# A change to a kernel

A Trainium2 kernel in Tile. Each change is traced through the code before it is run; then its result is given, and at the end why.

## The inputs

From the reference program:

~~~python
kernel_name = 'mk_adj_resnorm_d2_adj_1024_f61994'
def setup_inputs(seed: int = 0):
    np.random.seed(seed)
    _w = jnp.asarray
    def _rec_inputs():
        import jax
        import jax.numpy as jnp
        _gk = jax.random.key(seed)
        x = -0.0002928 + 1 * jax.random.normal(jax.random.fold_in(_gk, 1), (2708, 1024), jnp.float32)
        _w = (1.0 + jnp.arange(2708, dtype=jnp.float32)) ** -0.5
        _w = _w / _w.mean()
        _pij = jnp.clip(0.0014771 * _w[:, None] * _w[None, :], 0.0, 1.0)
        _a = jax.random.uniform(jax.random.fold_in(_gk, 2), (2708, 2708)) < _pij
        _af = _a.astype(jnp.float32)
        adj = _af
        return x, adj
    x, adj = _rec_inputs()
    def _L0_gnn_setup():
        import jax, jax.numpy as jnp
        import numpy as np
        import math
        SENT_DIM = 1024
        N_SENT = 4096
        key = jax.random.key(seed)
        ks = jax.random.split(key, 8)
        D = SENT_DIM
        s = 1.0 / math.sqrt(D)
        return {'sent_embed': jax.random.normal(ks[0], (N_SENT, D), dtype=jnp.float32), 'adj_tensor': jax.random.randint(ks[1], (N_SENT, N_SENT), 0, 2).astype(jnp.float32), 'W_q': jax.random.uniform(ks[2], (D, D), jnp.float32, -s, s), 'b_q': jax.random.uniform(ks[3], (D,), jnp.float32, -s, s), 'W_k': jax.random.uniform(ks[4], (D, D), jnp.float32, -s, s), 'b_k': jax.random.uniform(ks[5], (D,), jnp.float32, -s, s), 'W_v': jax.random.uniform(ks[6], (D, D), jnp.float32, -s, s), 'b_v': jax.random.uniform(ks[7], (D,), jnp.float32, -s, s)}
    _L0_gnn_all = _L0_gnn_setup()
    _L0_gnn_in = {k: v for k, v in _L0_gnn_all.items() if k in ('W_q', 'b_q', 'W_k', 'b_k', 'W_v', 'b_v', )}
    del _L0_gnn_all
    def _L1_gnn_setup():
        import jax, jax.numpy as jnp
        import numpy as np
        N = 8192
        IN_FEATURES = 1024
        OUT_FEATURES = 1024
        key = jax.random.key(seed)
        k_x, k_adj, k_w, k_b = jax.random.split(key, 4)
        x = jax.random.normal(k_x, (N, IN_FEATURES), dtype=jnp.float32)
        adj = jax.random.uniform(k_adj, (N, N), dtype=jnp.float32)
        stdv = 1.0 / np.sqrt(OUT_FEATURES)
        weight = jax.random.uniform(k_w, (IN_FEATURES, OUT_FEATURES), dtype=jnp.float32, minval=-stdv, maxval=stdv)
        bias = jax.random.uniform(k_b, (OUT_FEATURES,), dtype=jnp.float32, minval=-stdv, maxval=stdv)
        return {'x': x, 'adj': adj, 'weight': weight, 'bias': bias}
    _L1_gnn_all = _L1_gnn_setup()
    _L1_gnn_in = {k: v for k, v in _L1_gnn_all.items() if k in ('weight', 'bias', )}
    del _L1_gnn_all
    return {
        "x": x,
        "adj": adj,
        "L0_gnn_W_q": _L0_gnn_in["W_q"],
        "L0_gnn_b_q": _L0_gnn_in["b_q"],
        "L0_gnn_W_k": _L0_gnn_in["W_k"],
        "L0_gnn_b_k": _L0_gnn_in["b_k"],
        "L0_gnn_W_v": _L0_gnn_in["W_v"],
        "L0_gnn_b_v": _L0_gnn_in["b_v"],
        "L1_gnn_weight": _L1_gnn_in["weight"],
        "L1_gnn_bias": _L1_gnn_in["bias"],
    }
~~~

## The kernel

This version passes the check below. Parts that the changes do not touch are left out, as marked.

~~~python
import math
from contextlib import ExitStack
import concourse.bass as bass
import concourse.tile as tile
from concourse import mybir
from concourse._compat import with_exitstack
from concourse.masks import make_identity
F32 = mybir.dt.float32
BF16 = mybir.dt.bfloat16
I32 = mybir.dt.int32
U16 = mybir.dt.uint16
U8 = mybir.dt.uint8
AF = mybir.ActivationFunctionType
ALU = mybir.AluOpType
AX = mybir.AxisListType
PSUM = bass.MemoryType.PSUM
DRAM = bass.MemoryType.DRAM
P = 128
EPS = 1e-5
MASKED = -10000.0
FAR = 1.0e30
HALF = 512
HUB = 32
HUB_SLOTS = 11
HUB_KEYS = 80
FAMILY = 8
SLOTS = [15, 11, 8, 6, 5, 4, 3, 2] + [13, 5, 4, 4, 3, 3, 3, 2, 2, 2, 1, 1, 1, 0]
ALONE = [8]
MIXED = [7]
PIECE = 6
KEYS = 24
RANGES = 6
# ... lines 33 to 39 stand in the diff
def kernel_body(
    ctx: ExitStack,
    tc: tile.TileContext,
    x: bass.AP,
    xT: bass.AP,
    adj: bass.AP,
    adjT: bass.AP,
    wqT: bass.AP,
    wkT: bass.AP,
    wvT: bass.AP,
    bq: bass.AP,
    bk: bass.AP,
    bv: bass.AP,
    w1: bass.AP,
    b1: bass.AP,
    out: bass.AP,
):
    flag = sparse_part(ctx, tc, x, xT, adj, wqT, wkT, wvT, bq, bk, bv, w1, b1, out)
    with tc.If(flag > 0):
        dense_part(tc, x, xT, adj, adjT, wqT, wkT, wvT, bq, bk, bv, w1, b1, out)
def sparse_part(ctx, tc, x, xT, adj, wqT, wkT, wvT, bq, bk, bv, w1, b1, out):
    nc = tc.nc
    N, D = x.shape
    DC = D // P
    NH = D // HALF
    scale = 1.0 / math.sqrt(D)
    NB = (N + P - 1) // P
    assert NB == len(SLOTS)
    rows = [min(P, N - b * P) for b in range(NB)]
    NBP = NB * P
    G = P // HUB
    GW = N // G
    assert GW * G == N
    KW = HUB_KEYS + HUB_SLOTS + 5
    J0 = SLOTS[0]
    YW = D + 4
    URGENT = 2000
    last = [b for b in range(NB) if SLOTS[b] == 0]
    single = [b for b in range(NB) if SLOTS[b] == 1]
    dram = ctx.enter_context(tc.tile_pool(name="scratch", bufs=1, space=DRAM))
    y_ds = [dram.tile([n, YW], F32, name=f"y{f}_d") for f, n in enumerate((FAMILY * P, N - FAMILY * P))]
    x1_d = dram.tile([N, D], F32, name="x1_d")
    tab_ds = [dram.tile([n, REC], I32, name=f"tab{f}_d") for f, n in enumerate((FAMILY * P, NBP - FAMILY * P))]
    keys_d = dram.tile([P * KW, 1], F32, name="keys_d")
    flags = ctx.enter_context(tc.tile_pool(name="flags", bufs=1))
    flag = flags.tile([1, 1], I32, name="flag")
    es = ExitStack()
    with es:
        const = es.enter_context(tc.tile_pool(name="const", bufs=1))
        stat = es.enter_context(tc.tile_pool(name="stat", bufs=4))
        wm_pool = tc.alloc_tile_pool(name="wm", bufs=1, side="right", reuse_waits="tile")
        wv_pool = tc.alloc_tile_pool(name="wv", bufs=1, side="right", reuse_waits="tile")
        wk_pool = tc.alloc_tile_pool(name="wk", bufs=1, side="right")
        p_o = es.enter_context(tc.tile_pool(name="p_o", bufs=4, space=PSUM))
        p_tr = es.enter_context(tc.tile_pool(name="p_tr", bufs=3, space=PSUM))
        p_mm = es.enter_context(tc.tile_pool(name="p_mm", bufs=1, space=PSUM))
        lists = tc.alloc_tile_pool(name="lists", bufs=1)
        la = tc.alloc_tile_pool(name="la", bufs=3)
        wb = tc.alloc_tile_pool(name="wb", bufs=1)
        def load_rows(dst, src, r0, n, queue=nc.sync):
            m = n // 16 * 16
            queue.dma_start(out=dst[:m], in_=src[r0:r0 + m])
            if m < n:
                queue.dma_start(out=dst[m:n], in_=src[r0 + m:r0 + n])
        bq_sb = const.tile([P, DC], F32, name="bq_sb")
        bk_sb = const.tile([P, DC], F32, name="bk_sb")
        nc.sync.dma_start(out=bq_sb, in_=bq)
        nc.sync.dma_start(out=bk_sb, in_=bk)
# ... lines 108 to 121 left out
        tabs = const.tile([P, NB, REC], I32, name="tabs")
        degs = const.tile([P, NB], F32, name="degs")
        valid = const.tile([P, NB, max(SLOTS[1:])], F32, name="valid")
        less = const.tile([P, NB, max(SLOTS[1:])], F32, name="less")
# ... lines 126 to 128 left out
        slot0 = {b: sum(SLOTS[:b]) for b in range(NB)}
        slot0["hub"] = sum(SLOTS)
        scores = const.tile([P, sum(SLOTS) + HUB_SLOTS], F32, name="scores")
        nms = const.tile([P, NB], F32, name="nms")
# ... lines 133 to 139 left out
        own_i = lists.tile([P, NB], I32, name="own_i")
        nc.gpsimd.iota(own_i, pattern=[[P, NB]], base=0, channel_multiplier=1)
        own = lists.tile([P, NB], F32, name="own")
# ... lines 143 to 158 left out
        cnt = lists.tile([P, NB], F32, name="cnt")
        neg = lists.tile([P, NB], F32, name="neg")
        keys = lists.tile([P, NB, KEYS], F32, name="keys")
# ... lines 162 to 166 left out
        def load_adj():
            b = len(loaded)
            if b < NB:
# ... lines 170 to 222 left out
        xs = xa.tile([P, DC, NB], F32, name="xs", bufs=1)
        junka = xa.tile([P, P], F32, name="junka", bufs=1)
        xts = []
        def load_x():
            b = len(xts)
            if b == NB:
# ... lines 229 to 240 left out
        def y_block(b):
            r0, n = b * P, rows[b]
            xt = xts[b]
            if b == NB - 1:
# ... lines 245 to 248 left out
            y_d, o0 = y_ds[b >= FAMILY], r0 - FAMILY * P * (b >= FAMILY)
            if b == NB - 1:
# ... lines 251 to 275 left out
            if b < NB - 1:
# ... lines 277 to 426 left out
        families = [(0, FAMILY), (FAMILY, NB - FAMILY)]
        deg = lists.tile([P, NB], F32, name="deg")
# ... lines 429 to 434 left out
        def sort_begin(f):
            b0, nb = families[f]
            bs = slice(b0, b0 + nb)
            got = lists.tile([P, nb, KEYS], F32, name=f"got{f}")
            nc.vector.tensor_scalar(got, keys[:, bs, :], 0.0, None, op0=ALU.is_gt)
            capn = lists.tile([P, nb], F32, name=f"capn{f}")
            nc.vector.tensor_reduce(capn, got, AX.X, ALU.add)
# ... lines 442 to 515 left out
        for i in range(DC):
            for h in range(NH):
# ... lines 518 to 523 left out
                while done < EARLY * (i * NH + h + 1) // (DC * NH):
                    list_columns()
                    done += 1
                    if done == FAMILY + 1:
                        sort_begin(0)
                if not sorted_ and done > FAMILY + 2:
# ... lines 530 to 540 left out
        for b in range(FAMILY):
            while done < min(NB, EARLY + 2 * (b + 1)):
# ... lines 543 to 547 left out
            if b == FAMILY - DC // 2 - 3:
                wv_q = quarters_of("wv")
            elif FAMILY - DC // 2 - 2 <= b < FAMILY - 2:
                for c in range(2 * (b - FAMILY + DC // 2 + 2), 2 * (b - FAMILY + DC // 2 + 2) + 2):
# ... lines 552 to 555 left out
            if b == FAMILY - 4:
                sort_begin(1)
            if b == FAMILY - 3:
# ... lines 559 to 564 left out
        hp = es.enter_context(tc.tile_pool(name="hub", bufs=1, reuse_waits="tile"))
        wp = es.enter_context(tc.tile_pool(name="work", bufs=2, reuse_waits="tile"))
# ... lines 567 to 576 left out
        c_all = stat.tile([P, NB - 1, YW - D], F32, name="c_all", bufs=1)
        nc.vector.memset(c_all, 0.0)
        def row_constants(f):
            b0, end = families[f][0], min(sum(families[f]), NB - 1)
# ... lines 581 to 591 left out
        def gather_x(src, b):
            xr = wp.tile([P, D], F32, name="xr", bufs=3)
            return gather_at(src, tabs[:rows[b], b, ROW:ROW + 1], rows[b], xr)
        def gather_y(b):
            yg = wp.tile([P, YW], F32, name="yg")
            return gather_at(y_ds[b >= FAMILY][:, :], tabs[:rows[b], b, OFF:OFF + 1], rows[b], yg)
# ... lines 598 to 603 left out
        def flip(r, rT=None):
            rT = wp.tile([P, DC, P], F32, name="rT") if rT is None else rT
            for g in range(DC // 4):
                tr = p_tr.tile([P, 4, P], F32, name="tr")
                for k in range(4):
                    c = g * 4 + k
                    nc.tensor.transpose(tr[:, k, :], r[:, c * P:(c + 1) * P], ident)
                nc.scalar.copy(rT[:, g * 4:g * 4 + 4, :], tr)
            return rT
        def flip_shares(shares, rT=None):
            rT = wp.tile([P, DC, P], F32, name="rT") if rT is None else rT
            for g in range(DC // 4):
                tr = p_tr.tile([P, 4, P], F32, name="tr")
                for k in range(4):
                    c, at = g * 4 + k, 0
                    for r, to in shares:
                        n = to.shape[1]
                        nc.tensor.matmul(tr[:, k, at:at + n], r[:, c * P:(c + 1) * P], to, start=True, stop=True)
                        at += n
                nc.scalar.copy(rT[:, g * 4:g * 4 + 4, :], tr)
            return rT
        def project(rT, w):
            po = []
            for h in range(NH):
                acc = p_o.tile([P, HALF], F32, name="po")
                for c in range(DC):
                    put = nc.tensor.matmul(acc, rT[:, c, :], w[c // 4][h][:, c % 4, :],
# ... lines 631 to 634 left out
        def project_mean(rT, w):
            acc = p_o.tile([P, HALF], F32, name="po")
            with tc.high_priority(URGENT):
                for c in range(DC):
                    for g in range(G):
                        k = g % 2 * D // G
                        nc.tensor.matmul(acc[g * HUB:(g + 1) * HUB, :D // G], rT[:, c, :],
# ... lines 642 to 672 left out
            end = nc.vector.tensor_tensor(nmr[:n], nm[:n], rstd[:n], op=ALU.mult)
            applied.append(nc.scalar.activation(t[:n], t[:n], AF.Identity, bias=nmr[:n], scale=rstd[:n]))
            return end
        def norm_halves(t, stats):
            mv = stat.tile([P, 2], F32, name="mv")
            nc.vector.bn_aggr(out=mv, in_=stats.rearrange("p h e -> p (h e)"))
            lv = stat.tile([P, 1], F32, name="lv")
            nc.scalar.activation(lv, mv[:, 1:2], AF.Ln, bias=eps)
            near = stat.tile([P, 1], F32, name="near")
            nc.scalar.activation(near, lv, AF.Exp, scale=-0.5)
            ve = stat.tile([P, 1], F32, name="ve")
            nc.vector.scalar_tensor_tensor(ve, mv[:, 1:2], EPS, near, op0=ALU.add, op1=ALU.mult)
            nc.vector.tensor_scalar(ve, ve, near, -0.5, op0=ALU.mult, op1=ALU.mult)
            rstd = stat.tile([P, 1], F32, name="rstd")
            nc.vector.scalar_tensor_tensor(rstd, ve, 1.5, near, op0=ALU.add, op1=ALU.mult)
            nmr = stat.tile([P, 1], F32, name="nmr")
            nc.vector.scalar_tensor_tensor(nmr, mv[:, 0:1], -1.0, rstd, op0=ALU.mult, op1=ALU.mult)
            applied.append(nc.scalar.activation(t[:, :HALF], t[:, :HALF], AF.Identity, bias=nmr, scale=rstd))
            nc.vector.tensor_scalar(t[:, HALF:], t[:, HALF:], rstd, nmr, op0=ALU.mult, op1=ALU.add)
        def half_stats():
            return stat.tile([P, NH, nc.vector.BN_STATS_DIM], F32, name="halves", bufs=2)
        def score(yg, xg, s, n):
            nc.vector.scalar_tensor_tensor(junkv[:n], yg[:n, :D], scale, xg[:n], op0=ALU.mult, op1=ALU.mult,
                                           accum_out=s)
        def masked_scores(b, j0, s, yg, less):
            n, m = s.shape
            z = scores[:n, slot0[b] + j0:slot0[b] + j0 + m]
            nc.vector.scalar_tensor_tensor(z, s, yg[:n, D:D + 1], less, op0=ALU.add, op1=ALU.add)
            return z
        def pieces(J):
            parts = -(-J // PIECE)
            return [(J * i // parts, J * (i + 1) // parts) for i in range(parts)]
        def attend(b, got):
            J, n = SLOTS[b], rows[b]
            yg = gather_y(b)
            cut = pieces(J)
            for i, (j0, j1) in enumerate(cut):
                m = j1 - j0
                xg = [gather(x, b, j, n) for j in range(j0, j1)]
                s = stat.tile([P, PIECE], F32, name="s")
                for j in range(m):
                    score(yg, xg[j], s[:n, j:j + 1], n)
                z = masked_scores(b, j0, s[:n, :m], yg, less[:n, b, j0:j1])
                nm = nms[:n, b:b + 1] if len(cut) == 1 else stat.tile([P, 1], F32, name="nm", bufs=6)[:n]
                nc.vector.tensor_reduce(nm, z, AX.X, ALU.max, negate=True)
                if i:
                    both = nms[:n, b:b + 1] if i == len(cut) - 1 else stat.tile([P, 1], F32, name="nm", bufs=6)[:n]
                    nc.vector.tensor_tensor(both, nm, nm_past, op=ALU.min)
                    nm = both
                    turn = stat.tile([P, 1], F32, name="turn")
                    nc.scalar.activation(turn[:n], nm_past, AF.Exp, bias=nm, scale=-1.0)
                den = stat.tile([P, 1], F32, name="den")
                pr = stat.tile([P, PIECE], F32, name="pr")
                nc.scalar.activation(pr[:n, :m], z, AF.Exp, bias=nm, accum_out=den[:n])
                if i:
                    nc.vector.scalar_tensor_tensor(den[:n], den_past[:n], turn[:n], den[:n], op0=ALU.mult, op1=ALU.add)
                if i == len(cut) - 1:
                    rden = stat.tile([P, 1], F32, name="rden")
                    nc.vector.reciprocal(rden[:n], den[:n])
                    nc.vector.tensor_scalar(pr[:n, :m], pr[:n, :m], rden[:n], None, op0=ALU.mult)
                    if i:
                        nc.vector.tensor_scalar(turn[:n], turn[:n], rden[:n], None, op0=ALU.mult)
                if b in MIXED:
                    assert len(cut) == 1
                    nc.vector.tensor_tensor(nm, nm, valid[:n, b, 0:1], op=ALU.mult)
                    nc.vector.tensor_tensor(pr[:n, :m], pr[:n, :m], valid[:n, b, 0:m], op=ALU.mult)
                    r = mean_rows(b)
# ... lines 740 to 746 stand in the diff
                nm_past, den_past = nm, den
                if i == len(cut) - 1:
                    got[b] = r
                yield
        def mean_rows(b):
            n = rows[b]
            rest = stat.tile([P, 1], F32, name="rest")
            nc.vector.tensor_scalar(rest[:n], valid[:n, b, 0:1], -1.0, 1.0, op0=ALU.mult, op1=ALU.add)
            r = wp.tile([P, D], F32, name="r", bufs=RB)
            nc.scalar.activation(r[:n], xb_bc[0][:n], AF.Copy, scale=rest[:n])
            return r
        def attend_one(b, got):
            n = rows[b]
            xg = gather(x, b, 0, n)
            r = mean_rows(b)
            nc.vector.scalar_tensor_tensor(r[:n], xg[:n], valid[:n, b, 0:1], r[:n], op0=ALU.mult, op1=ALU.add)
            got[b] = r
            yield
            yg = gather_y(b)
            xg = gather(x, b, 0, n)
            s = stat.tile([P, 1], F32, name="s1")
            score(yg, xg, s[:n], n)
            masked_scores(b, 0, s[:n], yg, less[:n, b, 0:1])
            yield
        def finish0(b, po, xr):
            n = rows[b]
            t = xb_pools[0].tile([P, D], F32, name="t", bufs=3) if b in [0] + last else wp.tile([P, D], F32, name="t")
            for h in range(NH):
                hs = slice(h * HALF, (h + 1) * HALF)
                with tc.high_priority(URGENT):
                    nc.vector.tensor_add(t[:n, hs], po[h][:n], bias_bc[:n, hs])
            sm = stat.tile([P, 1], F32, name="sm")
            nc.vector.scalar_tensor_tensor(t[:n], t[:n], 0.0, xr[:n], op0=ALU.max, op1=ALU.add, accum_out=sm[:n])
            end = norm(t, sm, n)
            scatter(x1_d[:, :], b, n, t, "x1")
            return end
        def attend_shares(b, got):
            if b == "hub":
# ... lines 785 to 791 stand in the diff
                m = j1 - j0
                xg = [gather_slot(x, tab[:, j:j + 1], P, g_tile()) for j in range(j0, j1)]
                s = stat.tile([P, PIECE], F32, name="s")
                for j in range(m):
                    score(yg, xg[j], s[:, j:j + 1], P)
                z = masked_scores(b, j0, s[:, :m], yg, far_less[:, j0:j1])
                nm = stat.tile([P, 1], F32, name="nm", bufs=6)
                nc.vector.tensor_reduce(nm, z, AX.X, ALU.max, negate=True)
                if i:
                    both = stat.tile([P, 1], F32, name="nm", bufs=6)
                    nc.vector.tensor_tensor(both, nm, nm_past, op=ALU.min)
                    nm = both
                    turn = stat.tile([P, 1], F32, name="turn")
                    nc.scalar.activation(turn, nm_past, AF.Exp, bias=nm, scale=-1.0)
                den = stat.tile([P, 1], F32, name="den")
                pr = stat.tile([P, PIECE], F32, name="pr")
                nc.scalar.activation(pr[:, :m], z, AF.Exp, bias=nm, accum_out=den)
                if i:
                    nc.vector.scalar_tensor_tensor(den, den_past, turn, den, op0=ALU.mult, op1=ALU.add)
                    nc.vector.tensor_scalar(r, r, turn, None, op0=ALU.mult)
                else:
                    nc.scalar.activation(r, xg[0], AF.Copy, scale=pr[:, 0:1])
                for j in range(0 if i else 1, m):
                    nc.vector.scalar_tensor_tensor(r, xg[j], pr[:, j:j + 1], r, op0=ALU.mult, op1=ALU.add)
                nm_past, den_past = nm, den
                if i < len(pieces(J)) - 1:
                    yield
            joining.append([b, step[0]])
            yield
            tr = p_tr.tile([P, 4, P], F32, name="tr")
            nc.tensor.transpose(tr[:, 0, :], nm.to_broadcast([P, P]), ident)
            tops = stat.tile([P, P], F32, name="tops", bufs=1)
            nc.vector.tensor_add(tops, tr[:, 0, :], far)
            nc.vector.tensor_reduce(top, tops, AX.X, ALU.min)
            turn = stat.tile([P, 1], F32, name="turn")
            nc.scalar.activation(turn, nm, AF.Exp, bias=top, scale=-1.0)
            nc.vector.tensor_tensor(den, den, turn, op=ALU.mult)
            nc.vector.tensor_scalar(tops, far, 0.0, None, op0=ALU.is_equal)
            yield
            mm = p_mm.tile([P, HALF], F32, name="mm")
            nc.tensor.matmul(mm[:, :1], tops, den, start=True, stop=True)
            rden = stat.tile([P, 1], F32, name="rden")
            nc.vector.reciprocal(rden, mm[:, :1])
            nc.vector.tensor_tensor(turn, turn, rden, op=ALU.mult)
            take = stat.tile([P, to.shape[1]], F32, name=f"take{b}", bufs=1)
            nc.vector.tensor_scalar(take, to, turn, None, op0=ALU.mult)
            got[b] = r, take
            yield
        halves_turned = []
        def turn_pair(flips, pool):
            A = []
            for k, flip_to in enumerate(flips):
                rT = (pool if k else wp).tile([P, DC, P], F32, name="rT", bufs=2)
                A.append(flip_to(rT))
            if len(flips) == 1:
                return A, None
            (a11, a12), (a21, a22) = [(a[:, :DC // 2], a[:, DC // 2:]) for a in A]
            s_all = wm_pool.tile([P, 4, DC // 2, P], F32, name="s_all", tag="m3")
            S = [s_all[:, i] for i in range(4)]
            nc.vector.tensor_add(S[0], a21, a22)
            nc.vector.tensor_sub(S[1], S[0], a11)
            nc.vector.tensor_sub(S[2], a11, a21)
            halves_turned.append(nc.vector.tensor_sub(S[3], a12, S[1]))
            return A, S
        def differences():
            return [wm_pool.tile([P, DC // 2, HALF], F32, name=f"t{k}", tag=f"m{k - 2}") for k in (2, 3, 4)]
        def half_products(acc, a, w, start=True, stop=True):
            for k in range(DC // 2):
                put = nc.tensor.matmul(acc, a[:, k], w[:, k], start=start and k == 0, stop=stop and k == DC // 2 - 1,
                                       skip_group_check=True)
            return put
        def halves_of(t):
            return t[:, :HALF], t[:, HALF:]
        def bank():
            return p_o.tile([P, HALF], F32, name="po")
        def add(to, acc, what):
            with tc.high_priority(URGENT):
                nc.vector.tensor_add(to, acc, what)
        def pair_products(A, S, w, ts, base, to, whole, first_alone=False):
            (w11, t1), (w21, w22) = w
            t2, t3, t4 = ts
            (a11, a12), a22 = halves_of_turned(A[0]), halves_of_turned(A[1])[1]
            pa, pb, pc = bank(), bank(), bank()
            half_products(pa, a11, w11, stop=False)
            add(to[0][0], pa, base[0][0])
            half_products(pb, a12, w21)
            whole(0, 0, pb, to[0][0])
            if first_alone:
                half_products(pc, S[0], t1, stop=False)
                add(to[1][1], pc, base[1][1])
                half_products(pa, S[1], t2, start=False, stop=False)
                add(to[0][1], pa, base[0][1])
                half_products(pc, S[3], w22, start=False)
                whole(0, 1, pc, to[0][1])
                half_products(pa, S[2], t3, start=False)
                whole(1, 1, pa, to[1][1])
                pd = bank()
                add(to[1][0], pa, base[1][0])
                products.append(half_products(pd, a22, t4))
                whole(1, 0, pd, to[1][0])
                return
            half_products(pa, S[1], t2, start=False, stop=False)
            add(to[0][1], pa, base[0][1])
            half_products(pc, S[0], t1, stop=False)
            add(to[1][1], pc, base[1][1])
            half_products(pa, S[2], t3, start=False, stop=False)
            whole(1, 1, pa, to[1][1])
            half_products(pc, S[3], w22, start=False)
            whole(0, 1, pc, to[0][1])
            products.append(half_products(pa, a22, t4, start=False))
            whole(1, 0, pa, base[1][0])
        def halves_of_turned(a):
            return a[:, :DC // 2], a[:, DC // 2:]
        def project_pair(pair, A, S):
            ts = [(xb_pools[0] if k else wp).tile([P, D], F32, name="t", bufs=2 + k) for k in range(2)]
            bias = halves_of(bias_bc)
            def whole(k, h, acc, what):
                add(halves_of(ts[k])[h], acc, what)
            pair_products(A, S, wv_q, wv_t, [bias, bias], [halves_of(t) for t in ts], whole, pair == pairs[-1])
            return ts
        def finish_pair(pair, ts):
            for k, (b, t) in enumerate(zip(pair, ts)):
                ends = half_stats() if k and pair == pairs[-1] else None
                xr, sums = pair_x[b], [stat.tile([P, 1], F32, name=f"sm{h}", bufs=6) for h in range(NH)]
                for h in (0, 1) if k == 0 else (1, 0):
                    th = halves_of(t)[h]
                    nc.vector.scalar_tensor_tensor(th, th, 0.0, halves_of(xr)[h], op0=ALU.max, op1=ALU.add, accum_out=sums[h])
                    if ends is not None:
                        nc.vector.bn_stats(out=ends[:, h, :], in_=th)
                if ends is None:
                    norm(t, sums[0], P, sums[1])
                else:
                    norm_halves(t, ends)
                scatter(x1_d[:, :], b, P, t, "x1")
        nc.sync.dma_start(out=bias_bc, in_=bv.to_broadcast([P, D]))
        STEP, Y_END, P_END, END, SLOT, SMALL = 14.7, 2.8, 5.0, 3.3, 2.6, 1.5
        got, xb_bc, xb_pools, pair_x = {}, [], [], {}
# ... lines 929 to 941 stand in the diff
        for b in last:
            got[b] = None
        def run_job():
            b = jobs.pop(0)
            if b not in running:
                running[b] = (attend_one if b in single else attend_shares if b in (0, "hub") else attend)(b, got)
            next(running[b])
            J = HUB_SLOTS if b == "hub" else SLOTS[b]
            return 1.6 if b in single else SMALL + SLOT * J / len(pieces(J))
        def turn0(b):
            if b in last:
                rT = hp.tile([P, DC, HUB], F32, name="mean", tag="y0T")
                nc.scalar.copy(rT, xbT.unsqueeze(2).to_broadcast([P, DC, HUB]))
                return rT
            return flip_shares([got["hub"], got[0]]) if b == 0 else flip(got[b])
        credit = -STEP
        turned, done0 = {}, set(last)
        pending = None
        left_y = NB - FAMILY
        for i, (kind, b) in enumerate(steps):
            if pending is not None:
                pending[0](*pending[1:])
                credit -= END * (2 if pending[0] is finish_pair else 1)
                pending = None
            credit += STEP if kind != "p" else 2 * STEP - P_END
            step[0] = i
            for entry in joining[:]:
                if i >= entry[1] + 2:
                    entry[1] = i
                    next(running[entry[0]])
                    if entry[0] in got:
                        joining.remove(entry)
            if kind == "p" and b == pairs[0]:
                (q11, q12), (q21, q22) = wv_q
                wv_t = differences()
                nc.vector.tensor_sub(q12, q12, q11)
                nc.vector.tensor_sub(wv_t[0], q22, q12)
                nc.vector.tensor_sub(wv_t[1], wv_t[0], q11)
                nc.vector.tensor_sub(wv_t[2], q21, wv_t[0])
# ... lines 981 to 995 stand in the diff
                    row_constants(1)
                y_block(b)
                credit -= Y_END
                left_y -= 1
                if left_y == 0:
                    xa.release()
                    xb_pool = tc.alloc_tile_pool(name="xb", bufs=1, side="right", reuse_waits="tile")
                    xb_pools.append(xb_pool)
                    xb_bc.append(xb_pool.tile([P, D], F32, name="xb_bc"))
                    bcast_rows(xb_bc[0], xbT)
            elif kind == "v":
                xr = gather_x(x, b)
                pending = finish0, b, (project_mean if b in last else project)(turned[b], wv_q), xr
            else:
                for b_ in b:
                    pair_x[b_] = gather_x(x, b_)
                pending = finish_pair, b, project_pair(b, *turned[b])
        w1_q = quarters_of("w1")
        for i in range(2):
            for j in range(2):
                nc.sync.dma_start(out=w1_q[i][j], in_=w1[i * HALF:(i + 1) * HALF, j * HALF:(j + 1) * HALF].rearrange(
                    "(c p) n -> p c n", p=P))
        pending[0](*pending[1:])
        assert not jobs
        cap = stat.tile([P, NB], F32, name="cap", bufs=1)
        for b in range(NB):
            nc.vector.memset(cap[:, b:b + 1], float(SLOTS[b]))
        nc.vector.memset(cap[:HUB, 0:1], 1e9)
        nc.vector.memset(cap[HUB:2 * HUB, 0:1], float(ROW))
        if rows[-1] < P:
            nc.vector.memset(cap[:, NB - 1:NB], 1e9)
            nc.vector.memset(cap[:rows[-1], NB - 1:NB], float(SLOTS[-1]))
        over = stat.tile([P, NB], F32, name="over", bufs=1)
        nc.vector.tensor_tensor(over, degs, cap, op=ALU.is_gt)
        s0, b0 = slot0[single[0]], single[0]
        nc.vector.scalar_tensor_tensor(nms[:, b0:b0 + len(single)], scores[:, s0:s0 + len(single)], -1.0,
                                       valid[:, b0:b0 + len(single), 0], op0=ALU.mult, op1=ALU.mult)
        nc.vector.tensor_scalar(scores, scores, 0.0, None, op0=ALU.is_equal)
        zero = stat.tile([P, 1], F32, name="zero", bufs=1)
        nc.vector.tensor_reduce(zero, scores, AX.X, ALU.max)
        nc.vector.tensor_max(bad, bad, zero)
        low = stat.tile([P, NB], F32, name="low", bufs=1)
        nc.vector.tensor_scalar(low, nms, 9000.0, None, op0=ALU.is_gt)
        nc.vector.tensor_add(over, over, low)
        some = stat.tile([P, 1], F32, name="some", bufs=1)
        nc.vector.tensor_reduce(some, over, AX.X, ALU.max)
        nc.vector.tensor_max(some, some, bad)
        nc.vector.tensor_scalar(top2, top2, 9000.0, None, op0=ALU.is_gt)
        nc.vector.tensor_max(some, some, top2[:, 0:1])
        nc.vector.tensor_max(some, some, top2[:, 1:2])
        mm = p_tr.tile([P, 4, P], F32, name="tr")
        nc.tensor.matmul(mm[:, 0, :1], ones, some, start=True, stop=True)
        nc.vector.tensor_scalar(flag, mm[:1, 0, :1], 0.0, None, op0=ALU.is_gt)
        raised = nc.values_load(flag, min_val=0, max_val=1, skip_runtime_bounds_check_because="a comparison's result")
        xb_pool.release()
        cp = tc.alloc_tile_pool(name="c", bufs=1, side="right", reuse_waits="tile")
        (w11, t1), (w21, w22) = w1_q
        t2, t3, t4 = w1_t = differences()
        bias1 = hp.tile([P, D], F32, name="bias1", tag="bias")
        nc.sync.dma_start(out=bias1, in_=b1.to_broadcast([P, D]))
        units = [(20,), (19, 18), (17, 16), (15, 1), (14, 2), (7, 8), (9, 3), (4, 10), (6, 0), (5, 11), (12, 13)]
        assert sorted(last + [b for unit in units for b in unit]) == list(range(NB))
        last_norm = applied[-1]
        firsts = []
        def sum_rows(b, k=0, behind=None):
            if b == "hub":
# ... lines 1062 to 1068 stand in the diff
                    continue
                xg = gather_slot(x1_d[:, :], tab[:n, j:j + 1], n, g_tile())
                if j == 0:
                    put = nc.vector.tensor_scalar(r[:n], xg[:n], ok[:n, 0:1], None, op0=ALU.mult)
                    firsts.append(put)
                else:
                    put = nc.vector.scalar_tensor_tensor(r[:n], xg[:n], ok[:n, j:j + 1], r[:n], op0=ALU.mult, op1=ALU.add)
                if behind is not None:
                    follow(put, behind, same=True)
                    behind = None
            return r
        def gather_x1(b, k=0):
            n = rows[b]
            xr = (cp if k else wp).tile([P, D], F32, name="xr", bufs=2 if k else 3)
            follow(nc.scalar.copy(xr[:n], bias1[:n]), last_norm, same=True)
            return gather_at(x1_d[:, :], tabs[:n, b, ROW:ROW + 1], n, xr, ALU.add)
        def finish1(b, t, sums):
            n = rows[b]
            if sums is None:
                sums = [stat.tile([P, 1], F32, name=f"sm{h}", bufs=6) for h in range(NH)]
                for h in range(NH):
                    nc.scalar.activation(junks[:n, :HALF], halves_of(t)[h][:n], AF.Copy, accum_out=sums[h][:n])
            if len(sums) == NH:
                norm(t, sums[0], n, sums[1])
            else:
                norm_halves(t, sums[-1])
            scatter(out, b, n, t, "out")
        def turn1(unit, rs):
            return turn_pair([lambda rT, b=b, r=r: flip_shares([(part, to_h), (r, to_0)], rT) if b == 0 else flip(r, rT)
                              for b, r in zip(unit, rs)], cp)
        def work1(unit, A, S, xrs):
            ts = [wp.tile([P, D], F32, name="t", tag="t" if k % 2 == 0 else "yg") for k, _ in enumerate(unit)]
            sums = [[stat.tile([P, 1], F32, name=f"sm{h}", bufs=6) for h in range(NH)] for _ in unit]
            def whole(k, h, acc, what):
                with tc.high_priority(URGENT):
                    nc.vector.scalar_tensor_tensor(halves_of(ts[k])[h], acc, 1.0, what, op0=ALU.mult, op1=ALU.add,
                                                   accum_out=sums[k][h])
                    if k and unit == units[-1]:
                        if len(sums[k]) == NH:
                            sums[k].append(half_stats())
                        nc.vector.bn_stats(out=sums[k][-1][:, h, :], in_=halves_of(ts[k])[h])
            xs_ = [halves_of(xr) for xr in xrs]
            if S is None:
                (a11, a12), x0 = halves_of_turned(A[0]), xs_[0]
                pa, pb = bank(), bank()
                half_products(pa, a11, w11, stop=False)
                add(x0[1], pa, x0[1])
                half_products(pb, a11, t1, stop=False)
                half_products(pb, a12, w22, start=False)
                whole(0, 1, pb, x0[1])
                half_products(pa, a12, w21, start=False)
                whole(0, 0, pa, x0[0])
            else:
                pair_products(A, S, w1_q, w1_t, xs_, xs_, whole, unit == units[-1])
            return ts, sums
        got1, turned1, pending = {}, {}, []
        got1[0] = [sum_rows(b, k) for k, b in enumerate(units[0])]
        got1[1] = [sum_rows(b, k) for k, b in enumerate(units[1])]
        turned1[0] = turn1(units[0], got1.pop(0))
        follow(nc.vector.tensor_sub(t1, t1, w11), firsts[0], same=True)
        nc.vector.tensor_sub(t2, w22, t1)
        nc.vector.tensor_sub(t3, t2, w11)
        nc.vector.tensor_sub(t4, w21, t2)
        xrs = {0: [gather_x1(b, k) for k, b in enumerate(units[0])]}
        for i, unit in enumerate(units):
            for p in pending:
                finish1(*p)
# ... lines 1136 to 1142 left out
            if i == 4:
                sum_rows("hub")
            pending = list(zip(unit, *work1(unit, *turned1.pop(i), xrs.pop(i))))
            if i == 2:
                for b in last:
# ... lines 1148 to 1150 left out
        for pool in (cp, wv_pool, wm_pool):
# ... lines 1152 to 1156 left out
def dense_body(ctx, tc, x, xT, adj, adjT, wqT, wkT, wvT, bq, bk, bv, w1, b1, out):
    nc = tc.nc
    N, D = x.shape
    DC = D // P
    HALF = 512
    NH = D // HALF
# ... lines 1163 to 1186 left out
    stat = ctx.enter_context(tc.tile_pool(name="stat", bufs=4))
# ... lines 1188 to 1205 left out
    with ExitStack() as layer0:
# ... lines 1207 to 1211 left out
        with tc.tile_pool(name="projw", bufs=1) as wp, tc.tile_pool(name="projx", bufs=2) as xp, \
                tc.tile_pool(name="projp", bufs=4, space=PSUM) as pp:
            wk_sb = wp.tile([P, DC, D], F32, name="wk_sb")
            wv_sb = wp.tile([P, DC, D], F32, name="wv_sb")
            bv_sb = wp.tile([P, D], F32, name="bv_sb")
# ... lines 1217 to 1256 left out
        wp = layer0.enter_context(tc.tile_pool(name="work", bufs=3))
# ... lines 1258 to 1273 left out
        ident = wp.tile([P, P], F32, name="ident", bufs=1)
        make_identity(nc, ident)
        def scores(t, qT):
            q0, _ = span(t)
            got = []
            for ch in blocks[t]:
# ... lines 1280 to 1283 left out
                for i, (k0, nk) in enumerate(keys):
# ... lines 1285 to 1290 left out
                    z = wp.tile([P, HALF], F32, name="z", bufs=1)
# ... lines 1292 to 1298 left out
                got.append((s, den))
            return got
        def attend(t, soft):
            q0, nq = span(t)
            acc = [[p_av.tile([P, HALF], F32, name="acc") for _ in range(NH)] for _ in blocks[t]]
            def flip(c):
                k0, nk = chunks[c]
                tr = p_tr.tile([P, QB], F32, name="tr")
                for (s, _), ch in zip(soft, blocks[t]):
                    r0, n = chunks[ch]
                    nc.tensor.transpose(tr[:nk, r0 - q0:r0 - q0 + n], s[:n, k0:k0 + nk], ident[:n, :n])
                pT = wp.tile([P, QB], F32, name="pT")
                if c % 2:
                    nc.vector.tensor_copy(pT[:nk, :nq], tr[:nk, :nq])
                else:
                    nc.scalar.copy(pT[:nk, :nq], tr[:nk, :nq])
                return pT
            pT = flip(0)
            for c in range(NC):
                k0, nk = chunks[c]
                v = wp.tile([P, D], F32, name="v")
                load_rows(v, v_d, k0, nk)
                ahead = flip(c + 1) if c + 1 < NC else None
# ... lines 1322 to 1328 left out
            for j, ch in enumerate(blocks[t]):
                r0, n = chunks[ch]
                xr = wp.tile([P, D], F32, name="xr", bufs=1)
                load_rows(xr, x, r0, n)
                rden = stat.tile([P, 1], F32, name="rden")
                nc.vector.reciprocal(rden[:n], soft[j][1][:n])
                y = wp.tile([P, D], F32, name="y", bufs=2)
# ... lines 1336 to 1338 left out
                nc.vector.tensor_add(y[:n], y[:n], xr[:n])
# ... lines 1340 to 1346 left out
    with tc.tile_pool(name="l1", bufs=1, reuse_waits="tile") as lp, \
            tc.tile_pool(name="p_h", bufs=4, space=PSUM) as p_h, \
            tc.tile_pool(name="p_o", bufs=4, space=PSUM) as p_o:
# ... lines 1350 to 1424 left out
~~~

## The check

Each version is built for the chip and then run in the instruction-level simulator with its race detector on. The run must end, and the outputs must be finite and agree with the reference within bounds. A version can fail by a data race, a semaphore race, a deadlock, NaN or inf, wrong values, a read of memory that it has not written, or a refusal by the build. The simulator fills memory that was never written with NaN and refuses most reads of bytes that still belong to an earlier tile. Tile gives a tile its slot at its first write; tiles of one tag take their slots in the order in which the code first writes them, while other ready work may be reordered; a deadlock over slots is found when the kernel is built.

## Change 1, to the kernel above

~~~diff
--- before.py
+++ after.py
@@ -33,7 +33,7 @@
 CLASSES = list(range(1, 14)) + [15, 17, 20, 24]
 EARLY = 15
 G1 = 9
-RB = 3
+RB = 4
 REC = 28
 ROW, DEG, OFF = 24, 25, 26
 @with_exitstack
@@ -740,7 +740,12 @@
                 elif i:
                     nc.vector.tensor_scalar(r[:n], r[:n], turn[:n], None, op0=ALU.mult)
                 else:
-                    r = xb_pools[0].tile([P, D], F32, name="r") if b in ALONE else wp.tile([P, D], F32, name="r", bufs=RB)
+                    if b in ALONE:
+                        r = xb_pools[0].tile([P, D], F32, name="r")
+                    elif b == 1:
+                        r = wp.tile([P, D], F32, name="r1", tag="xr", bufs=3)
+                    else:
+                        r = wp.tile([P, D], F32, name="r", bufs=RB)
                     nc.scalar.activation(r[:n], xg[0][:n], AF.Copy, scale=pr[:n, 0:1])
                 for j in range(0 if i or b in MIXED else 1, m):
                     nc.vector.scalar_tensor_tensor(r[:n], xg[j][:n], pr[:n, j:j + 1], r[:n], op0=ALU.mult, op1=ALU.add)
@@ -785,7 +790,7 @@
                 J, tab, far_less, rec, to, far, top, r = HUB_SLOTS, tab_h, less_h, rec_h, to_h, far_h, top2[:, 0:1], part
             else:
                 J, tab, far_less, rec, to, far, top = J0, tab0, less0, tab0, to_0, far_0, top2[:, 1:2]
-                r = wp.tile([P, D], F32, name="r", bufs=RB)
+                r = wp.tile([P, D], F32, name="t")
             yg = wp.tile([P, YW], F32, name="yg")
             gather_at(y_ds[0][:, :], rec[:, OFF:OFF + 1], P, yg)
             for i, (j0, j1) in enumerate(pieces(J)):
@@ -929,13 +934,13 @@
         running = {}
         joining, step = [], [0]
         jobs = [6, 5, 4, 3, 2, 2, 1, 1, "hub", "hub", 0, 0, 0]
-        pairs = [(7, 20), (19, 18), (17, 8), (16, 11), (15, 10), (9, 14), (13, 12)]
+        pairs = [(5, 4), (3, 2), (1, 0), (7, 20), (19, 18), (17, 8), (16, 11), (15, 10), (9, 14), (13, 12)]
         late_jobs = [7, 20, 8, 19, 18, 8, 17, 8, 16, 11, 15, 10, 20, 9, 14, 19, 13, 12, 18]
         late = set(late_jobs)
         jobs, late_jobs = jobs + late_jobs, len(late_jobs)
-        steps = [("y", 8), ("y", 9), ("y", 10), ("y", 11), ("y", 12), ("v", 6), ("y", 13), ("v", 5), ("y", 14), ("v", 4), ("y", 15), ("v", 3),
-                 ("y", 16), ("v", 2), ("y", 17), ("y", 18), ("y", 19), ("y", 20), ("y", 21)]
-        steps += [("v", b) for b in [1, 0] + last] + [("p", pair) for pair in pairs]
+        steps = [("y", b) for b in range(FAMILY, NB)]
+        steps.insert(6, ("v", 6))
+        steps += [("v", b) for b in last] + [("p", pair) for pair in pairs]
         def blocks_of(step):
             return [] if step[0] == "y" else [step[1]] if step[0] == "v" else list(step[1])
         assert sorted(b for step_ in steps for b in blocks_of(step_)) == list(range(NB))
@@ -981,15 +986,15 @@
             for c in [c for st in steps[i:i + 3] for c in blocks_of(st) if not (left_y and c in late)]:
                 while c not in done0 and c not in got and c != 0:
                     credit -= run_job()
-            while 0 in jobs and i >= 15:
+            while 0 in jobs and i >= 12:
                 credit -= run_job()
-            while jobs and credit > 0 and len([c for c in got if c not in done0 and c not in ALONE and c != "hub"]) < (RB - 1 if left_y else RB):
+            while jobs and credit > 0 and len([c for c in got if c not in done0 and c not in ALONE and c != "hub"]) < (NB if left_y else RB):
                 if left_y and len(jobs) <= late_jobs:
                     break
                 credit -= run_job()
             for k, c in steps[i:i + 2]:
-                if k != "y" and c not in turned and not (left_y and k == "p"):
-                    turned[c] = turn0(c) if k == "v" else turn_pair([lambda rT, r=got[b_]: flip(r, rT) for b_ in c], xb_pools[0])
+                if k != "y" and c not in turned and not (left_y and (k == "p" or c in last)):
+                    turned[c] = turn0(c) if k == "v" else turn_pair([lambda rT, b_=b_, r=got[b_]: flip(r, rT) if b_ else flip_shares([got["hub"], r], rT) for b_ in c], xb_pools[0])
                     done0.update(blocks_of((k, c)))
             if kind == "y":
                 if b == NB - 5:
@@ -1062,7 +1067,7 @@
                 n, tab, ok, r = P, tab_h, valid_h, part
             else:
                 n, tab, ok = (P, tab0, valid0) if b == 0 else (rows[b], tabs[:, b, :SLOTS[b]], valid[:, b, :SLOTS[b]])
-                r = (cp if k else wp).tile([P, D], F32, name="r", bufs=RB)
+                r = (cp if k else wp).tile([P, D], F32, name="r", bufs=3 if k else RB)
             for j in range(tab.shape[1] if b else J0):
                 if j == 0 and b not in [0, "hub"] + single + MIXED:
                     gather_slot(x1_d[:, :], tab[:n, 0:1], n, r)
~~~

### Trace

1. The diff, in order.
 - `RB` goes from 3 to 4: tag `r` of `wp` gains one [P, D] F32 slot, 4096 bytes per partition.
 - Block 1's `r` moves to tag `xr` of `wp` (3 slots, shared with `gather_x`).
 - Block 0's `r` moves to tag `t` of `wp` (2 slots, shared with `finish0` and `project_pair`).
 - `pairs` gains (5,4), (3,2), (1,0). `steps` becomes y8..y13, v6, y14..y21, v21, then ten pairs: indices 0-5, 6, 7-14, 15, 16-25.
 - Block 0 is forced from i = 12, and the cap while `left_y` becomes `NB`. Block 21's turn waits for `left_y == 0`, and `turn_pair` gets a `flip_shares` case.
 - In layer 1 the `cp` tile `r` keeps 3 slots, while `wp` has 4.

2. Schedule by hand. `credit` starts at -14.7.
 - i=0: 0, no job; y8 leaves -2.8.
 - i=1: 11.9. Job 6 costs 9.3 and job 5 costs 11.9, giving -9.3; y leaves -12.1.
 - i=2: 2.6. Job 4 costs 14.5; after y, -14.7.
 - i=3: about 0. Rounding decides whether job 3 (17.1) runs here or at i=4; both leave -8.0 after i=4.
 - i=5: 6.7. The first piece of block 2 (J=8, two pieces, 11.9) runs, and then `turned[6]`.
 - i=6: 6.7. The second piece of 2.
 - i=7: `finish0(6)`, then the first piece of 1. i=8: the second piece.
 - i=10 and 11: the hub's two pieces. i=12: the three pieces of block 0.

3. Tag `r`, early: do five tiles meet four slots? Blocks 6, 5, 4 and 3 hold four. Block 2's first write is traced at i=5, just before `flip(got[6])`. Its slot comes from that flip. The flip needs r6 (complete), a `tr` slot and an `rT` slot; none needs r2 or the four `xg` tiles that r2 reads. Ready work may pass a writer waiting for its slot, so the flip proceeds and frees r6. The passing code already has this shape: `s_all` of tag `m3`, one slot, is written for the next pair before `project_pair` of the current pair is traced. No cycle follows.

4. Tag `xr`, three slots. x6 is gathered at i=6 and last read by `finish0` at i=7. r1 is written at i=7 and read by the flip traced at i=17. x21 lives from i=15 to the start of i=16. At i=16 x5 and x4 join r1: exactly three. At i=17 `finish_pair` of (5,4) comes first, then the turn of (1,0), then x3 and x2. Each new tile finds its predecessor's last reader already traced, so this count closes at 3 of 3. The dtype and shape match the tag.

5. Tag `t` of `wp`, two slots. t6 is used over i=6-7, as `finish0(6)` allocates it. r0 is taken at i=12 and held to the `flip_shares` traced at i=17. t21 comes from `xb_pools[0]`, since 21 is in `last`. At i=16 pair (5,4) takes one `wp` slot (k=0) and one `xb` slot. At i=17 pair (3,2) needs one after 5's scatter, already traced. r0 plus one rotating tile fits two slots.

6. Is block 0 ready when turned? The hub's second run at i=11 appends [hub, 11]; it continues at i=13 and ends at i=15. Block 0 joins at i=12, continues at i=14 and ends at i=16, where `got[0]` is set. The pair (1,0) is index 18, turned at i=17 through `steps[i:i+2]`. So `got["hub"]` and `got[0]` both exist when the lambda's default `r=got[b_]` is evaluated. The forced loop skips c = 0, and 1 is in `got` since i=8, so no `KeyError` and no empty-job pop.

7. `tops` has one slot: hub writes it at i=13 and reads it last in the matmul of i=15, while block 0's `tops` is first written at i=14. Does the hub's matmul need anything of block 0's? It takes hub `tops`, hub `den` and an `mm` bank. Block 0's wait holds one of three `tr` banks, leaving two for y21. The hub's matmul can go ahead, so the wait ends. The held `nm` (6 slots), `den` and `turn` (4 each) count one or two at a time.

8. Values of the new pair case. `flip_shares([got["hub"], r], rT)` takes the same two shares in the same order as `turn0(0)` and fills the given `rT`, of the same shape. `b_=0` selects it and every other block selects `flip`. `finish_pair` applies relu plus x, the norm and a scatter to `x1_d` with P rows; blocks 0-5 all have 128 rows. `bias_bc` enters through `base`, as `finish0` adds it directly.

9. In-place weights. `tensor_sub(q12, q12, q11)` now fires at i=16, for `pairs[0]` = (5,4). Direct users of `wv_q` are v6 (i=6) and v21 (i=15), both traced earlier, so the tracker orders these reads ahead of the write. `differences()` and `s_all` take `wm` tags after the last `y_block` at i=14. `turn_pair` at i=15 uses `xb_pools[0]`, which exists after i=14.

10. Late jobs. At i=15 five unturned blocks (5,4,3,2,1) stop the cap loop; at i=16 four (3,2,1,0) do. At i=17 jobs 7 and 20 are forced, with `xb_bc` present and r3, r2 flipped at i=16. At i=18, 7, 20, 19 and 18 make four `r` tiles. At i=19, after (7,20) turned, 19, 18, 17 and perhaps 16 make four; 8 lies in `xb`. Block 8 gets its three runs and each single two. `row_constants(1)` still fires at y17, before any late job.

11. Space. Growth is 4096 bytes in `wp`; `cp` is held at its old size. Pool sizes in the left-out lines prevent a total, so this remains an open but small risk. In layer 1 an extra `wp` slot only loosens waits.

12. Weighing: no printed line gives a wrong value, an unordered access or an unwritten read. The riskiest new access is r2's write into the slot of r6, closed by `flip(got[6])`, which depends on nothing of block 2; next is the `xr` count of exactly three at i=16, closed by `pending` running first. Remaining doubt lies in space and in hidden ordering edges in the gather helpers. The forecast is a pass.

Verdict before the run: it passes the check (chance of passing: 77 in 100).

### Result

The version passed the check.

## Why change 1 passed

A near version read memory that it had not written, or went out of bounds:

~~~text
RuntimeError: Attempt to read data for sbuf tensor xbT_135 (id: 17) accessed memory that's uninitialized
~~~

From that version to this one:

~~~diff
--- before.py
+++ after.py
@@ -994,5 +994,5 @@
                 credit -= run_job()
             for k, c in steps[i:i + 2]:
-                if k != "y" and c not in turned and not (left_y and k == "p"):
+                if k != "y" and c not in turned and not (left_y and (k == "p" or c in last)):
                     turned[c] = turn0(c) if k == "v" else turn_pair([lambda rT, b_=b_, r=got[b_]: flip(r, rT) if b_ else flip_shares([got["hub"], r], rT) for b_ in c], xb_pools[0])
                     done0.update(blocks_of((k, c)))
~~~

The easiest break is the transpose of block 21, the only member of `last` (`NB` is 22). The new `steps` put y21 at index 14 and v21 directly after it, at 15. The look-ahead `for k, c in steps[i:i + 2]` therefore meets block 21 at i=14, and the turning loop stands before `y_block(b)` in the body, while `left_y` is still 1. There `turn0(21)` would trace `nc.scalar.copy(rT, xbT.unsqueeze(2)...)`.

The near version excluded only `k == "p"` while `left_y` was nonzero, so it did trace that copy. Its message is a read of `xbT_135` "that's uninitialized". The writer's lines are left out. The message and the `b == NB - 1` branches in `y_block` make it likely that block 21's own y step fills `xbT`.

The added `or c in last` delays the turn to i=15. By then y21 is traced, and `bcast_rows(xb_bc[0], xbT)` behind `left_y == 0` has read the same tile. The old order needed no guard: v1 and v0 stood between y21 and v21, so block 21 was turned two steps after y21.

The rule comes from the code and the message: Tile follows traced order, and a read traced before its write has no producer to wait for.

On a chip. No chip run of this version is shown, and a pass in the simulator leaves that open.

The trace in hindsight. The forecast was right, but the decisive risk was not examined. Step 1 notes that block 21's turn "waits for `left_y == 0`", yet no step asks what that protects; `xbT` is never named. Step 12 ranks r2's slot and the `xr` count above it.

Step 5 is false in "t6 is used over i=6-7": `finish0(6)` runs as `pending` and first writes the tile at i=7. The two-slot count still holds. Step 10 gives the wrong reason at i=15: after the three forced runs of block 0 at i=12, `credit` is about -5.3 there, so `credit > 0` already ends the loop before the count of five matters. At i=16 `credit` is about 15.8, and there the four blocks do stop it.

Step 11 and the "hidden ordering edges" of step 12 rested on left-out lines. The pass settles that the pools fit and the build finds no slot cycle, including the five `r` tiles and block 0's `tops`.

To carry over. When a step list with look-ahead is reordered, check for each step that now follows its producer directly whether the look-ahead reads the producer's tile before the producer is traced, and which guard stops it.
